# A change to a kernel

A Trainium2 kernel in raw Bass. Each change is traced through the code before it is run; then its result is given, and at the end why.

## The inputs

From the reference program:

~~~python
kernel_name = 'mk_seq_postln_d1_jaxref_r2_eff1e5'
_drawn_inputs = setup_inputs
def setup_inputs(seed: int=0):
    np.random.seed(seed)
    _w = jnp.asarray
    def _L0_attn_setup():
        import jax, jax.numpy as jnp
        import numpy as np
        import math
        NUM_RFS = 512
        DIM = 512
        OUT_DIM = 512
        B, S = (4, 1024)
        def _rfs(xw, ab, AB, gs):
            dot_products = jnp.einsum('...d,rd->...r', xw, ab[:, None] * gs)
            correction = (0.5 * jnp.sum(xw * xw, axis=-1))[..., None] * (ab * ab)
            return 1.0 / math.sqrt(NUM_RFS) * AB * jnp.exp(dot_products - correction)
        key = jax.random.key(seed)
        k1, k2, k3, k4 = jax.random.split(key, 4)
        x = jax.random.normal(k1, (B, S, DIM), dtype=jnp.float32) * 0.03
        input_weights = jax.random.normal(k2, (OUT_DIM, DIM), dtype=jnp.float32) * 0.03
        xis = jax.random.uniform(k3, (NUM_RFS,), dtype=jnp.float32) * 0.5
        proj_matrix = jax.random.normal(k4, (NUM_RFS, DIM), dtype=jnp.float32)
        return {'x': x, 'input_weights': input_weights, 'xis': xis, 'proj_matrix': proj_matrix}
    _L0_attn_in = _L0_attn_setup()
    def _L0_ffn_setup():
        import jax, jax.numpy as jnp
        import numpy as np
        INPUT_SIZE = 512
        OUTPUT_SIZE = 512
        key = jax.random.key(seed)
        kx, kt, kp, ktn, kpn = jax.random.split(key, 5)
        x = jax.random.normal(kx, (8, 1024, INPUT_SIZE), dtype=jnp.float32)
        theta = jax.random.normal(kt, (INPUT_SIZE, OUTPUT_SIZE), dtype=jnp.float32) * 0.02
        phi = jax.random.normal(kp, (INPUT_SIZE, OUTPUT_SIZE), dtype=jnp.float32) * 0.02
        theta_noise = jax.random.normal(ktn, (INPUT_SIZE, OUTPUT_SIZE), dtype=jnp.float32) * 0.01
        phi_noise = jax.random.normal(kpn, (INPUT_SIZE, OUTPUT_SIZE), dtype=jnp.float32) * 0.01
        return {'x': x, 'theta': theta, 'phi': phi, 'theta_noise': theta_noise, 'phi_noise': phi_noise}
    _L0_ffn_in = _L0_ffn_setup()
    _d = {'L0_attn_x': _L0_attn_in['x'], 'L0_attn_input_weights': _L0_attn_in['input_weights'], 'L0_attn_xis': _L0_attn_in['xis'], 'L0_attn_proj_matrix': _L0_attn_in['proj_matrix'], 'L0_ffn_theta': _L0_ffn_in['theta'], 'L0_ffn_phi': _L0_ffn_in['phi'], 'L0_ffn_theta_noise': _L0_ffn_in['theta_noise'], 'L0_ffn_phi_noise': _L0_ffn_in['phi_noise']}
    _x0 = _d['L0_attn_x']
    _d['L0_attn_x'] = jax.random.normal(jax.random.fold_in(jax.random.key(seed), 1), (4, 2048, 512), dtype=_x0.dtype)
    del _x0
    return _d
def setup_inputs(seed=0):
    import zlib
    import numpy as np
    out = dict(_drawn_inputs(seed))
    spreads = {}
    factors = {'L0_ffn_theta': 8.0, 'L0_ffn_theta_noise': 8.0}
    for name, (base, spread) in spreads.items():
        noise = np.random.default_rng([zlib.crc32(name.encode()), seed]).standard_normal(out[name].shape)
        drawn = base * np.exp(spread * noise) if base else spread * noise
        out[name] = jnp.asarray(drawn.astype(out[name].dtype))
    for name, factor in factors.items():
        out[name] = (out[name] * factor).astype(out[name].dtype)
    return out
~~~

## The kernel

This version passes the check below. Parts that the changes do not touch are left out, as marked.

~~~python
from contextlib import ExitStack
import numpy as np
import concourse.bass as bass
from concourse import mybir
P = 128
ALU = mybir.AluOpType
ACT = mybir.ActivationFunctionType
F32 = mybir.dt.float32
F32R = mybir.dt.float32r
EPS = 1e-5
TWO_PI_A = 6.28125
TWO_PI_B = float(np.float32(2 * np.pi - TWO_PI_A))
ROUNDER = 1.5 * 2.0**23
PI_INSIDE = float(np.nextafter(np.float32(np.pi), np.float32(0)))
HALF_PI = float(np.float32(np.pi / 2))
def build(nc, xT, x, wT, xis, gsT, theta, phi, theta_noise, phi_noise, out):
    T, D = x.shape
# ... lines 18 to 21 left out
    C = D // P
    H = C // 2
    Q = H * P
    assert D == R == O == B == C * P and T % (2 * B) == 0 and NB >= 4
# ... lines 26 to 29 left out
    turned_dram = [nc.dram_tensor(f"turned_pair_{p}", (2 * D, P), F32, kind="Internal").ap() for p in range(2)]
    norms_dram = [nc.dram_tensor(f"token_norms_{k}", (B,), F32, kind="Internal").ap() for k in range(2)]
    with ExitStack() as ctx:
        sb = lambda name, shape, dt=F32: ctx.enter_context(nc.sbuf_tensor(name, shape, dt))
# ... lines 34 to 38 left out
        sem = lambda name: ctx.enter_context(nc.semaphore(name))
# ... lines 40 to 47 left out
        x_tok = sb("x_tok", [P, 2, C, D])
        F_hi = sb("F_hi", [P, C, B], F32R)
        F_lo, F_raw = sb_two_views("F_lo", [P, C, B])
        z = sb("z", [P, C, D])
# ... lines 52 to 55 left out
        late = sb("late", [P, 8, D])
        parts = late.rearrange("p (q t i) d -> p q i t d", q=2, i=2)
        turned_squares = [late[:, 4 * p + 2:4 * p + 4] for p in range(2)]
        o_tile = sb("o_tile", [P, 2, D])
        unused = sb("unused", [P, D])
# ... lines 61 to 69 left out
        squares = [
            [expo[:, 0, :], expo[:, 1, :], late[:, 4, :], late[:, 5, :]],
            [o_tile[:, 0, :], o_tile[:, 1, :], late[:, 6, :], late[:, 7, :]],
# ... lines 73 to 86 left out
        mv = sb("mv", [P, C, 2])
        neg_mean1 = sb("neg_mean1", [P, C])
# ... lines 89 to 132 left out
        neg_mean2_made, shift2_made, damp_made = sem("neg_mean2_made"), sem("shift2_made"), sem("damp_made")
# ... lines 134 to 139 left out
        mix_done, y_made, stats_made, mv_made = sem("mix_done"), sem("y_made"), sem("stats_made"), sem("mv_made")
        z_made, neg_mean1_made, first_var_made = sem("z_made"), sem("neg_mean1_made"), sem("first_var_made")
# ... lines 142 to 144 left out
        var2_made, rstd2_made, out_made = sem("var2_made"), sem("rstd2_made"), sem("out_made")
# ... lines 146 to 152 left out
        PLAIN = 2
# ... lines 154 to 160 left out
        MOVED = NB - 1 - PLAIN
# ... lines 162 to 164 left out
        def joins_done(b, p, order, *names):
            return 2 * JOINS * (b - PLAIN) + JOINS * p + JOIN_CREDIT + max(order.index(name) for name in names) + 1
# ... lines 167 to 179 left out
        def _(sp):
# ... lines 181 to 193 left out
            def store_out(b, j):
                sp.wait_ge(out_made, C * b + j + 1)
                sp.dma_start(out_tiles[b][j], o_tile[:, j % 2, :]).then_inc(out_stored[j % 2], 16)
            def store_squares(b, p):
                sp.wait_ge(squares_turned, 2 * (b - PLAIN) + p + 1)
# ... lines 199 to 202 left out
            def fetch_halves(b, p):
                sp.wait_ge(squares_stored[p], 64 * (b - PLAIN + 1))
# ... lines 205 to 227 left out
            def step(b, slot, ahead, first=False, moved=False):
# ... lines 229 to 237 left out
                if ahead:
                    sp.wait_ge(y_made, C * (b + 1))
# ... lines 240 to 249 left out
            sp.wait_ge(y_made, C * 2)
# ... lines 251 to 268 left out
                sp.wait_ge(out_stored[k], STORE_CREDIT + 16 * NB * C // 2)
        @block.gpsimd
        def _(pool):
            pool.memset(norm_col[:, :, :], 0.0).then_inc(columns_cleared, 1)
            pool.memset(neg_half[:, :], -0.5).then_inc(exponent_set, 1)
            pool.memset(eps[:, :], EPS).then_inc(exponent_set, 1)
            pool.memset(minus_one[:, :], -1.0).then_inc(exponent_set, 1)
            pool.memset(ident[:, :], 0.0).then_inc(ident_made, 1)
            pool.wait_ge(ident_made, 1)
            pool.affine_select(out=ident[:, :], in_=ident[:, :], compare_op=ALU.not_equal, fill=1.0,
                               base=0, pattern=[[-1, P]], channel_multiplier=1).then_inc(ident_made, 1)
            for c in range(C):
                pool.wait_ge(wT_hi_made, c + 1)
                pool.tensor_tensor(turned(zT_lo, c), z[:, c, :], turned(zT_hi, c).bitcast(F32), ALU.subtract).then_inc(wT_lo_made, 1)
            def add_noise(buf, c, noise, loaded, n):
                pool.wait_ge(loaded[c], 16)
                pool.dma_start(buf[:, c, :], by_chunk(noise)[:, c, :], accum_op=ALU.add).then_inc(noise_added[n + c], 16)
            steps = 0
            def count_turns(angles, whole_turns, c, n, offset):
                nonlocal steps
                angle, turns = angles[:, c, :], whole_turns[:, c, :]
                pool.wait_ge(noise_added[n + c], 16)
                if offset:
                    pool.tensor_scalar(angle, angle, offset, 1.0, ALU.add, ALU.mult).then_inc(trig_step, 1)
                    steps += 1
                    pool.wait_ge(trig_step, steps)
                pool.tensor_scalar(turns, angle, 1.0 / (2 * np.pi), ROUNDER, ALU.mult, ALU.add).then_inc(trig_step, 1)
                steps += 1
                pool.wait_ge(trig_step, steps)
                if n:
                    pool.tensor_scalar(turns, turns, -ROUNDER, -TWO_PI_A, ALU.add, ALU.mult).then_inc(turns_made, 1)
                    return
                pool.tensor_scalar(turns, turns, -ROUNDER, -TWO_PI_A, ALU.add, ALU.mult).then_inc(trig_step, 1)
                steps += 1
                pool.wait_ge(trig_step, steps)
                pool.tensor_tensor(angle, angle, turns, ALU.add).then_inc(turns_made, 1)
            for c in range(C):
                add_noise(theta_angle, c, theta_noise, theta_loaded, 0)
            for c in range(C - 1):
                count_turns(theta_angle, theta_turns, c, 0, HALF_PI)
            for c in range(C):
                add_noise(phi_angle, c, phi_noise, phi_loaded, C)
            def root2(b, j):
                n = C * b + j + 1
                pool.wait_ge(mv2_made, n)
                pool.wait_ge(damp_made, 2 * (b + 1))
                pool.tensor_tensor(var_eps2[:, j:j + 1], mv2[:, j, 1:2], damp[:, j:j + 1], ALU.add).then_inc(var2_made, 1)
# ... lines 316 to 322 stand in the diff
            def sum_chunks(k, raw):
                pool.wait_ge(sine_made, 4 * C)
                pool.tensor_tensor(chunk_sums[k], raw[:, 0:H, :], raw[:, H:C, :], ALU.add).then_inc(chunk_sums_made, 1)
                pool.wait_ge(chunk_sums_made, 2 * k + 1)
                pool.tensor_tensor(chunk_sums[k][:, 0, :], chunk_sums[k][:, 0, :], chunk_sums[k][:, 1, :],
                                   ALU.add).then_inc(chunk_sums_made, 1)
            def pair_sum(b, p):
                pool.wait_ge(square_done, 2 * C * b + C * p + C + SQUARE_CREDIT)
                pool.tensor_tensor(parts[:, p, :, 0, :], parts[:, p, :, 0, :], parts[:, p, :, 1, :], ALU.add).then_inc(sum_made, 2)
            def pair_residual2(b, p):
                pool.wait_ge(mag_made, C * b + 2 * p + 2)
                pool.tensor_tensor(parts[:, p, :, 0, :], z[:, 2 * p:2 * p + 2, :], parts[:, p, :, 0, :], ALU.add).then_inc(y2_made, 2)
            def pair_scale2(b, p):
                n = C * b + 2 * p + 2
                both = slice(2 * p, 2 * p + 2)
                pool.wait_ge(mv2_made, n)
                pool.wait_ge(damp_made, 2 * b + 2)
                pool.tensor_tensor(var_eps2[:, both], mv2[:, both, 1], damp[:, both], ALU.add).then_inc(var2_made, 2)
                pool.tensor_tensor(neg_mean2[:, both], mv2[:, both, 0], minus_one[:, :], ALU.mult).then_inc(neg_mean2_made, 2)
                pool.wait_ge(var2_made, n)
                pool.tensor_tensor(rstd2[:, both], var_eps2[:, both], neg_half[:, :], ALU.pow).then_inc(rstd2_made, 2)
                pool.wait_ge(rstd2_made, n)
                pool.wait_ge(neg_mean2_made, n - C)
                pool.tensor_tensor(shift2[:, both], neg_mean2[:, both], rstd2[:, both], ALU.mult).then_inc(shift2_made, 2)
            pool.wait_ge(exponent_set, 3)
            count_turns(theta_angle, theta_turns, 3, 0, HALF_PI)
            pool.wait_ge(squares_made, 2 * C)
            pool.wait_ge(xT_lo_made, C)
            for c in range(C):
                count_turns(phi_angle, phi_turns, c, C, 0.0)
            make_damp(0, first_var_made)
            sum_chunks(0, theta_turns)
# ... lines 355 to 361 stand in the diff
                pair_scale2(b - 1, 0)
                pair_scale2(b - 1, 1)
                make_damp(b, mv_made)
                pair_sum(b, 0)
                pair_residual2(b, 0)
            step(PLAIN, behind_plain=True)
            with pool.Fori(PLAIN + 1, NB) as b:
                step(b)
            pool.wait_ge(square_done, 2 * C * NB + SQUARE_CREDIT - 1)
            pool.tensor_tensor(parts[:, 1, 1, 0, :], parts[:, 1, 1, 0, :], parts[:, 1, 1, 1, :], ALU.add).then_inc(sum_made, 1)
            pool.wait_ge(mag_made, C * NB - 1)
            pool.tensor_tensor(parts[:, 1, 1, 0, :], z[:, 3, :], parts[:, 1, 1, 0, :], ALU.add).then_inc(last_residual_made, 1)
            pair_scale2(NB - 1, 0)
            root2(NB - 1, 2)
            root2(NB - 1, 3)
        @block.scalar
        def _(act):
            act.sem_inc(square_done, SQUARE_CREDIT)
            def sum_square(q, j, slot, k):
                n = C * (q - NORMS_ON_PE) + j
                if not (isinstance(q, int) and n == 0):
                    act.wait_ge(sumsq_done, n)
                nc.scalar.activation(unused[:, :], x_tok[:, slot, j, :], ACT.Square,
                                     accum_out=norm_col[:, k, j:j + 1]).then_inc(sumsq_done, 1)
            def square_columns(q, c, src):
                nc.scalar.activation(squares[q][c], src[:, c, :], ACT.Square).then_inc(squares_made, 1)
            def copy_norms(q):
                act.wait_ge(norm_done, q + 1)
                nc.scalar.activation(norm_bc[:, q % 2, :], norm_ps[q][:, :], ACT.Copy).then_inc(norm_copied, 1)
            def split_hi(b, raw):
                act.wait_ge(xT_loaded, 16 * (b + 1))
                for c in range(C):
                    nc.scalar.activation(xT_hi[:, c, :], raw[:, c, :], ACT.Copy).then_inc(xT_hi_made, 1)
            for c in range(C):
                act.wait_ge(gs_loaded[c], 16)
                nc.scalar.activation(gs_hi[:, c, :], gs_raw[:, c, :], ACT.Copy).then_inc(gs_hi_made, 1)
                act.wait_ge(wT_loaded[c], 16)
                nc.scalar.activation(turned(zT_hi, c), z[:, c, :], ACT.Copy).then_inc(wT_hi_made, 1)
                square_columns(0, c, z)
            act.wait_ge(xis_loaded, 16)
            nc.scalar.activation(AB[:, :], ab[:, :], ACT.Exp).then_inc(AB_made, 1)
            split_hi(0, xT_first)
            for c in range(C):
                square_columns(1, c, xT_first)
            copy_norms(0)
            def weights(j, n):
                k = n % 2
                act.wait_ge(expo_made, n + 1)
                nc.scalar.activation(W_raw[:, k, :], expo[:, k, :], ACT.Exp, scale=ab[:, j:j + 1]).then_inc(exp_done, 2)
                act.wait_ge(exp_done, 2 * (n + 1))
                act.wait_ge(W_scale_made, 1)
                nc.scalar.activation(W_hi[:, j, :], W_raw[:, k, :], ACT.Copy,
                                     scale=W_scale[:, j:j + 1]).then_inc(W_hi_made, 1)
            def features(n, j, k=None):
                exponents = F_raw[:, j, :] if k is None else expo[:, k, :]
                act.wait_ge(expo_made, n + 1)
                nc.scalar.activation(F_hi[:, j, :], exponents, ACT.Exp, scale=ab[:, j:j + 1]).then_inc(exp_done, 1)
                nc.scalar.activation(F_raw[:, j, :], exponents, ACT.Exp, scale=ab[:, j:j + 1]).then_inc(exp_done, 1)
            for n, (q, j) in enumerate(FIRST_EXPONENTS):
                if q == 0:
                    weights(j, n)
                else:
                    if j == 0:
                        copy_norms(1)
                    features(n, j, n % 2)
            act.wait_ge(project_done, 2 * C)
            act.wait_ge(columns_cleared, 1)
            act.wait_ge(x_loaded[1], 16)
            for j in range(C):
                sum_square(2, j, 1, 0)
            split_hi(1, xT_second)
            def sine(angles, raw, c, hi, n):
                act.wait_ge(angle_made, n + c + 1)
                nc.scalar.activation(hi, angles[:, c, :], ACT.Sin).then_inc(sine_made, 1)
                nc.scalar.activation(raw[:, c, :], angles[:, c, :], ACT.Sin).then_inc(sine_made, 1)
            def cosine(c):
                sine(theta_angle, theta_turns, c, cos_hi[:, c, :], 0)
# ... lines 439 to 444 stand in the diff
                    nc.scalar.activation(turned(zT_hi, j), turn_ps[j % 2][:, :], ACT.Copy).then_inc(zT_hi_made, 1)
                def square(j, part):
                    act.wait_ge(phase_done, PHASE_ORDER_FIRST.index((j, part)) + 1)
                    nc.scalar.activation((re2_first, im2_first)[part][:, j, :], first_phase_ps[part][j][:, :],
                                         ACT.Square).then_inc(square_done, 1)
# ... lines 450 to 461 stand in the diff
                        act.wait_ge(first_var_made, j)
# ... lines 463 to 469 stand in the diff
                token_variance(0)
                round_turned(2)
                cosine(1)
                token_variance(1)
                round_turned(3)
                token_variance(2)
                cosine(2)
                token_variance(3)
                act.wait_ge(x_loaded[0], 16 * 2)
                sum_square(3, 0, 0, 1)
                sum_square(3, 1, 0, 1)
                cosine(3)
                sum_square(3, 2, 0, 1)
                for c in range(C):
                    sine(phi_angle, phi_turns, c, sine_chunk(c, True), C)
                    if c == 0:
                        sum_square(3, 3, 0, 1)
                act.wait_ge(sine_made, 4 * C)
                features(2 * C, 0, 0)
                square(0, 0)
                features(2 * C + 1, 1, 1)
                square(1, 0)
                features(2 * C + 2, 2)
                features(2 * C + 3, 3)
                square(2, 0)
                square(3, 0)
                square(0, 1)
                square(1, 1)
                square(2, 1)
                magnitude(0)
                magnitude(1)
                square(3, 1)
                act.wait_ge(xT_loaded, 16 * 3)
                round_columns(0)
                magnitude(2)
                round_columns(1)
                magnitude(3)
            def pair_roots(b, p):
                act.wait_ge(sum_made, C * b + 2 * p + 2)
                nc.scalar.activation(parts[:, p, :, 0, :], parts[:, p, :, 0, :], ACT.Sqrt).then_inc(mag_made, 2)
            def norm2(b, j):
                p, i = j // 2, j % 2
                act.wait_ge(shift2_made, C * (b - 1) + j + 1)
                act.wait_ge(out_stored[i], 32 * b + 16 * p + STORE_CREDIT)
                nc.scalar.activation(o_tile[:, i, :], parts[:, p, i, 0, :], ACT.Identity, scale=rstd2[:, j:j + 1],
                                     bias=shift2[:, j:j + 1]).then_inc(out_made, 1)
            def second_step():
                b = 1
                def round_centred(n, hi, raw):
                    act.wait_ge(centred, H * (n + 1))
                    nc.scalar.activation(hi, raw, ACT.Copy).then_inc(centred_hi_made, 1)
# ... lines 521 to 537 stand in the diff
                        act.wait_ge(out_made, 2 * part + (j - 2) + 1)
                    act.wait_ge(phase_done, 2 * C * b + use + 1)
                    nc.scalar.activation(parts[:, j // 2, j % 2, part, :], token_ps[use % 4][:, :],
                                         ACT.Square).then_inc(square_done, 1)
                def round_sums(name):
                    k = QUARTER_SUMS.index(name)
                    both = slice(H * k, H * k + H)
                    act.wait_ge(sums_made, SUMS_ORDER.index(name) + 1)
                    nc.scalar.activation(T_hi[:, both, :], plain_T_lo[:, both, :], ACT.Copy).then_inc(sums_hi_made, 1)
                square(0, 0)
                act.wait_ge(x_loaded[1], 16 * 2)
                sum_square(b + 3, 0, 1, 0)
                sum_square(b + 3, 1, 1, 0)
                square(1, 0)
                round_sums("T1")
                round_sums("T3")
                square(0, 1)
                sum_square(b + 3, 2, 1, 0)
                sum_square(b + 3, 3, 1, 0)
                square(1, 1)
                round_sums("T2")
                round_sums("T4")
                square(2, 0)
                act.wait_ge(xT_loaded, 16 * (b + 3))
                round_columns(0)
                pair_roots(b, 0)
                square(3, 0)
                round_columns(1)
                square(2, 1)
                square(3, 1)
            def step(b, pair, slot, more, ahead):
                s = b - PLAIN
                order = QUARTER_ORDER if more else QUARTER_ORDER_LAST
                join_order = JOIN_ORDER if more else JOIN_ORDER_LAST
                def round_halves(p):
                    act.wait_ge(halves_landed[p], 48 * (s + 1))
                    nc.scalar.activation(zT_hi[:, p, 0:3 * Q], zT_raw[:, p, 0:3 * Q], ACT.Copy).then_inc(halves_hi_made, 1)
                def round_first(p):
                    act.wait_ge(turn_done, C * PLAIN + 2 * p + 1)
                    nc.scalar.activation(zT_hi[:, p, 0:2 * Q], turn_ps[0][:, :], ACT.Copy).then_inc(halves_hi_made, 1)
                def round_second(p):
                    act.wait_ge(turn_done, C * PLAIN + 2 * p + 2)
                    nc.scalar.activation(zT_raw[:, p, 6 * Q:7 * Q], turn_ps[1][:, 0:Q], ACT.Copy).then_inc(halves_hi_made, 1)
                    nc.scalar.activation(zT_hi[:, p, 2 * Q:3 * Q], turn_ps[1][:, Q:2 * Q], ACT.Copy).then_inc(halves_hi_made, 1)
                def round_half_sums(p):
                    act.wait_ge(half_sums_made, 8 * s + 4 * p + 4)
                    nc.scalar.activation(zT_hi[:, p, 3 * Q:7 * Q], zT_raw[:, p, 3 * Q:7 * Q],
                                         ACT.Copy).then_inc(half_sums_hi_made, 1)
                def copy_first(p):
                    act.wait_ge(quarter_done, 2 * QUARTERS * s + QUARTERS * p + order.index("M1") + 1)
                    from_bank = (QUARTER_PS[p] if more else QUARTER_PS_LAST)["M1"]
                    nc.scalar.activation(parts[:, p, 0, 0, :], from_bank[:, :], ACT.Copy).then_inc(first_copied, 1)
                def square_tile(p, i):
                    act.wait_ge(joined, joins_done(b, p, join_order, *(("C11", "C12"), ("C21", "C22"))[i]))
                    nc.scalar.activation(parts[:, p, i, :, :], parts[:, p, i, :, :], ACT.Square).then_inc(square_done, 2)
# ... lines 593 to 597 left out
                if more:
# ... lines 599 to 601 left out
                    features(C * (b + 2), 0, 0)
                    round_halves(0)
                    features(C * (b + 2) + 1, 1, 1)
                    round_half_sums(0)
                    features(C * (b + 2) + 2, 2, 0)
                    features(C * (b + 2) + 3, 3, 1)
# ... lines 608 to 638 left out
                def square_part(name, i, part):
                    act.wait_ge(joined, joins_done(b, 1, join_order, name))
                    nc.scalar.activation(parts[:, 1, i, part, :], parts[:, 1, i, part, :], ACT.Square).then_inc(square_done, 1)
# ... lines 642 to 658 left out
        def _(pe):
# ... lines 660 to 716 left out
            def plain_turn(b, j):
                if b == 0:
                    pe.wait_ge(z_made, j + 1)
                else:
                    pe.wait_ge(y_made, C * b + j + 1)
# ... lines 722 to 725 left out
            def turn(b, j):
                pe.wait_ge(y_made, C * b + j + 1)
                if j >= 2:
                    pe.wait_ge(half_sums_made, 8 * (b - PLAIN) + 4)
# ... lines 730 to 736 left out
            def first_step():
# ... lines 738 to 754 left out
                pe.wait_ge(y_made, C)
# ... lines 756 to 767 left out
            def second_step():
# ... lines 769 to 793 left out
                for use, (j, part) in enumerate(PHASE_ORDER):
                    pe.wait_ge(centred_lo_made, H * (part + 1))
                    pe.wait_ge(zT_made, C * b + j + 1 + TURN_CREDIT)
                    if use < 4:
                        pe.wait_ge(y_made, C * b + use + 1)
# ... lines 799 to 818 left out
            def pair_products(b, p):
                s = b - PLAIN
                o = lambda name: QUARTER_PS[p][name][:, :]
                for name in QUARTER_ORDER:
                    if name == "M1":
                        pe.wait_ge(halves_lo_made, 2 * s + p + 1)
                        if p == 0:
                            pe.wait_ge(y_made, C * b + 1)
# ... lines 827 to 829 left out
                    if name == "M6":
                        pe.wait_ge(half_sums_lo_made, 2 * s + p + 1)
                        if p == 0:
                            pe.wait_ge(y_made, C * b + 2)
# ... lines 834 to 836 left out
                    if name == "M7":
                        if p == 0:
                            pe.wait_ge(y_made, C * b + 3)
# ... lines 840 to 842 left out
                    if name == "M5":
                        if p == 0:
                            pe.wait_ge(y_made, C * b + 4)
# ... lines 846 to 866 left out
            def last_pair_products(b, p):
                s = b - PLAIN
                o = lambda name: QUARTER_PS_LAST[name][:, :]
                for name in QUARTER_ORDER_LAST:
                    if name == "M1":
                        pe.wait_ge(halves_lo_made, 2 * MOVED + 2 * p + 1)
                        if p == 0:
                            pe.wait_ge(y_made, C * b + 1)
# ... lines 875 to 877 left out
                    if name == "M6":
                        pe.wait_ge(half_sums_lo_made, 2 * s + p + 1)
                        if p == 0:
                            pe.wait_ge(y_made, C * b + 2)
# ... lines 882 to 884 left out
                    if name == "M7":
                        if p == 0:
                            pe.wait_ge(y_made, C * b + 3)
# ... lines 888 to 890 left out
                    if name == "M5":
                        if p == 0:
                            pe.wait_ge(y_made, C * b + 4)
# ... lines 894 to 943 left out
            step(PLAIN, behind_plain=True)
            with pe.Fori(PLAIN + 1, NB - 1) as b:
# ... lines 946 to 948 left out
        def _(dve):
# ... lines 950 to 1006 left out
            steps = 0
            def reduce_angle(angles, whole_turns, c, n):
                nonlocal steps
                dve.wait_ge(turns_made, n + c + 1)
                if n:
                    tt(angles[:, c, :], angles[:, c, :], whole_turns[:, c, :], ALU.add).then_inc(angle_step, 1)
                    steps += 1
                    dve.wait_ge(angle_step, steps)
                stt(out=angles[:, c, :], in0=whole_turns[:, c, :], scalar=TWO_PI_B / TWO_PI_A, in1=angles[:, c, :],
                    op0=ALU.mult, op1=ALU.add).then_inc(angle_step, 1)
                steps += 1
                dve.wait_ge(angle_step, steps)
                ts(angles[:, c, :], angles[:, c, :], PI_INSIDE, -PI_INSIDE, ALU.min, ALU.max).then_inc(angle_made, 1)
            def split_cosine(c):
                dve.wait_ge(sine_made, 2 * (c + 1))
                lower(cos_lo[:, c, :], theta_turns[:, c, :], cos_hi[:, c, :]).then_inc(cos_made, 1)
            def split_sine(c):
                dve.wait_ge(sine_made, 2 * (C + c + 1))
                lower(sine_chunk(c, False), phi_turns[:, c, :], sine_chunk(c, True)).then_inc(sin_made, 1)
            def turn_norms(q, k):
                dve.wait_ge(sumsq_done, C * (q - NORMS_ON_PE + 1))
                nc.vector.transpose(norm_row[:, k, :], norm_col[:, k, :]).then_inc(norms_turned, 1)
            turn_norms(2, 0)
            for c in range(C):
                split_lo(1, c, xT_second)
            def halves(n, j, src, src_made, st, st_made):
                dve.wait_ge(src_made, n)
                nc.vector.bn_stats(st[:, j, :], src).then_inc(st_made, 1)
            def moments(j, st, m, m_made):
                nc.vector.bn_aggr(m[:, j, :], st[:, j, :]).then_inc(m_made, 1)
            def normalise(n, j, dst, src, root_made, m, root, dst_made):
                dve.wait_ge(root_made, n)
                ts(dst, src, m[:, j, 0:1], root[:, j:j + 1], ALU.subtract, ALU.mult).then_inc(dst_made, 1)
            def first_residual2(j):
                dve.wait_ge(mag_made, j + 1)
                tt(mag_first[:, j, :], z[:, j, :], mag_first[:, j, :], ALU.add).then_inc(y2_made, 1)
            def first_stats2(j):
                halves(j + 1, j, mag_first[:, j, :], y2_made, stats2, stats2_made)
            def first_moments2(j):
                dve.wait_ge(stats2_made, j + 1)
                moments(j, stats2, mv2, mv2_made)
            def first_norm2(j):
                dve.wait_ge(out_stored[j % 2], 16 * (j // 2) + STORE_CREDIT)
                normalise(j + 1, j, o_tile[:, j % 2, :], mag_first[:, j, :], rstd2_made, mv2, rstd2, out_made)
            def residual1(b, slot, j):
                dve.wait_ge(mix_done, C * b + j + 1)
                tt(z[:, j, :], token_ps[j][:, :], x_tok[:, slot, j, :], ALU.add).then_inc(y_made, 1)
# ... lines 1054 to 1060 stand in the diff
                dve.wait_ge(neg_mean1_made, j + 1)
                ts(z[:, j, :], z[:, j, :], neg_mean1[:, j:j + 1], None, ALU.add).then_inc(z_made, 1)
            def split_turned(b, j):
                dve.wait_ge(zT_hi_made, C * b + j + 1)
                lower(turned(zT_lo, j), turn_ps[j % 2][:, :], turned(zT_hi, j)).then_inc(zT_made, 1)
            def next_exponent(b, slot, j, banks=project_ps + project_ps):
                if j >= 2:
                    dve.wait_ge(exp_done, 2 * (C * (b + 2) + j - 1))
                exponent(C * (b + 2) + j, j, slot, banks[j], expo[:, j % 2, :])
            def pair_stats2(b, p, i):
                dve.wait_ge(y2_made, C * b + 2 * p + 2)
                nc.vector.bn_stats(stats2[:, 2 * p + i, :], parts[:, p, i, 0, :]).then_inc(stats2_made, 1)
            def pair_stats2_made(b, p):
                dve.wait_ge(stats2_made, C * b + 2 * p + 2)
            def pair_moments2(p):
                for i in range(2):
                    moments(2 * p + i, stats2, mv2, mv2_made)
            def split_columns(b, h):
                both = slice(H * h, H * h + H)
                dve.wait_ge(xT_hi_made, C * b + H * h + H)
                lower(xT_lo[:, both, :], xT_raw[:, both, :], xT_hi[:, both, :]).then_inc(xT_lo_made, H)
            def split_feature_pair(n, h):
                both = slice(H * h, H * h + H)
                dve.wait_ge(exp_done, 2 * (n + 1))
                lower(F_lo[:, both, :], F_raw[:, both, :], F_hi[:, both, :]).then_inc(F_made, H)
            def first_step():
                b, slot = 0, 0
                dve.wait_ge(x_loaded[slot], 16)
                residual1(b, slot, 0)
                residual1(b, slot, 1)
                take_mean(0)
                residual1(b, slot, 2)
                reduce_angle(theta_angle, theta_turns, 0, 0)
                take_mean(1)
                residual1(b, slot, 3)
                dve.wait_ge(norms_loaded, 16)
                next_exponent(b, slot, 0)
                split_turned(b, 0)
                take_mean(2)
                take_mean(3)
                next_exponent(b, slot, 1)
                reduce_angle(theta_angle, theta_turns, 1, 0)
                split_turned(b, 1)
                split_cosine(0)
                split_turned(b, 2)
                reduce_angle(theta_angle, theta_turns, 2, 0)
                split_turned(b, 3)
# ... lines 1108 to 1110 left out
                reduce_angle(phi_angle, phi_turns, 0, C)
                split_cosine(3)
                reduce_angle(phi_angle, phi_turns, 1, C)
                split_sine(0)
                reduce_angle(phi_angle, phi_turns, 2, C)
                split_sine(1)
                reduce_angle(phi_angle, phi_turns, 3, C)
                split_sine(2)
                turn_norms(3, 1)
                split_sine(3)
                for j in range(2, C):
                    exponent(2 * C + j, j, slot, project_ps[j % 2], F_raw[:, j, :])
                split_features(2 * C, 0)
                split_features(2 * C + 1, 1)
                split_features(2 * C + 2, 2)
                split_features(2 * C + 3, 3)
                def add_squares(j):
                    dve.wait_ge(square_done, C + j + 1 + SQUARE_CREDIT)
                    tt(re2_first[:, j, :], re2_first[:, j, :], im2_first[:, j, :], ALU.add).then_inc(sum_made, 1)
                add_squares(0)
                add_squares(1)
                add_squares(2)
                first_residual2(0)
                first_residual2(1)
                add_squares(3)
            def second_step():
                b, slot = 1, 1
                dve.wait_ge(x_loaded[slot], 16)
                def centre(k):
                    raw = (theta_turns, phi_turns)[k]
                    dve.wait_ge(mean_done, k + 1)
                    for c in range(C):
                        stt(out=raw[:, c, :], in0=turn_ps[k][:, :], scalar=-1.0 / D, in1=raw[:, c, :],
                            op0=ALU.mult, op1=ALU.add).then_inc(centred, 1)
                def split_centred(n, lo, raw, hi):
                    dve.wait_ge(centred_hi_made, n + 1)
                    lower(lo, raw, hi).then_inc(centred_lo_made, 1)
                for j in range(2):
                    dve.wait_ge(y2_made, j + 1)
                    residual1(b, slot, j)
                split_columns(2, 0)
                split_columns(2, 1)
                centre(0)
                first_residual2(2)
                dve.wait_ge(y2_made, 3)
                residual1(b, slot, 2)
                centre(1)
# ... lines 1158 to 1181 stand in the diff
                split_turned(b, 2)
                next_exponent(b, slot, 3)
# ... lines 1184 to 1192 stand in the diff
                first_moments2(1)
                split_features(C * (b + 2) + 3, 3)
                upper_cos, lower_cos, upper_sin, lower_sin = [plain_T_lo[:, H * k:H * k + H, :] for k in range(4)]
                T1, T4, T3, T2 = upper_cos, lower_cos, upper_sin, lower_sin
# ... lines 1197 to 1202 stand in the diff
                tt(T2, lower_sin, T1, ALU.subtract).then_inc(sums_made, 1)
                dve.wait_ge(sums_made, 3)
                tt(T4, lower_cos, T2, ALU.subtract).then_inc(sums_made, 1)
                first_stats2(2)
                first_stats2(3)
                first_moments2(2)
                first_moments2(3)
                def split_sums(name):
                    k = QUARTER_SUMS.index(name)
                    both = slice(H * k, H * k + H)
                    dve.wait_ge(sums_hi_made, SUMS_ORDER.index(name) + 1)
                    lower(T_lo[:, both, :], plain_T_lo[:, both, :], T_hi[:, both, :]).then_inc(T_made, 1)
                split_sums("T1")
                pair_sum(b, 0)
                split_sums("T3")
                turn_norms(b + 3, 0)
                first_norm2(2)
                first_norm2(3)
                split_sums("T2")
                pair_residual2(b, 0)
                split_sums("T4")
                pair_sum(b, 1)
                split_columns(b + 2, 0)
            def pair_sum(b, p):
                dve.wait_ge(square_done, 2 * C * b + C * p + C + SQUARE_CREDIT)
                tt(parts[:, p, :, 0, :], parts[:, p, :, 0, :], parts[:, p, :, 1, :], ALU.add).then_inc(sum_made, 2)
            def pair_residual2(b, p):
                dve.wait_ge(mag_made, C * b + 2 * p + 2)
                tt(parts[:, p, :, 0, :], z[:, 2 * p:2 * p + 2, :], parts[:, p, :, 0, :], ALU.add).then_inc(y2_made, 2)
            def step(b, pair, slot, more, ahead, behind_plain=False):
                s = b - PLAIN
                order = QUARTER_ORDER if more else QUARTER_ORDER_LAST
                join_order = JOIN_ORDER if more else JOIN_ORDER_LAST
                def turn_squares(p):
                    both = slice(2 * p, 2 * p + 2)
                    dve.wait_ge(y_made, C * b + 2 * p + 2)
                    nc.vector.transpose(turned_squares[p], z[:, both, :]).then_inc(squares_turned, 1)
                def sum_halves(p, A11, A12, A21, A22):
                    n = 8 * s + 4 * p
                    S1, S2, S3, S4 = [zT_raw[:, p, (3 + k) * Q:(4 + k) * Q] for k in range(4)]
                    tt(S1, A22, A21, ALU.add).then_inc(half_sums_made, 1)
                    tt(S3, A11, A21, ALU.subtract).then_inc(half_sums_made, 1)
                    dve.wait_ge(half_sums_made, n + 1)
                    tt(S2, S1, A11, ALU.subtract).then_inc(half_sums_made, 1)
                    dve.wait_ge(half_sums_made, n + 3)
                    tt(S4, A12, S2, ALU.subtract).then_inc(half_sums_made, 1)
# ... lines 1249 to 1299 left out
                if behind_plain:
# ... lines 1301 to 1308 left out
                    stats1(b, 0)
                    pair_moments2(0)
                    stats1_made(b, 0)
                    dve.wait_ge(damp_made, 2 * b - 1)
                    moments1(0)
                else:
# ... lines 1315 to 1318 left out
                    stats1(b, 0)
                    stats1_made(b, 0)
                    residual1(b, slot, 1)
                    moments1(0)
                if more:
# ... lines 1324 to 1330 left out
                    stats1(b, 1)
                    pair_moments2(1)
                    stats1_made(b, 1)
                    residual1(b, slot, 3)
                    moments1(1)
                    turn_squares(1)
                    stats1(b, 2)
                    stats1_made(b, 2)
                    stats1(b, 3)
                    moments1(2)
                    stats1_made(b, 3)
                    dve.wait_ge(norms_loaded, 16 * (b + 2 - NORMS_ON_PE + 1))
                    next_exponent(b, slot, 0, wide_project_ps)
                    moments1(3)
# ... lines 1345 to 1375 left out
                stats1(b, 1)
                stats1_made(b, 1)
                pair_residual2(b - 1, 1)
                moments1(1)
# ... lines 1380 to 1384 left out
                stats1(b, 2)
                stats1_made(b, 2)
                split_first(0)
                moments1(2)
                residual1(b, slot, 3)
                split_second(0)
                stats1(b, 3)
                stats1_made(b, 3)
                moments1(3)
# ... lines 1394 to 1415 left out
            for slot in range(2):
                step(PLAIN + slot, 1, slot, True, True, behind_plain=(slot == 0))
# ... lines 1418 to 1461 left out
~~~

## The check

Each version is built for the chip and then run in the instruction-level simulator with its race detector on. The run must end, and the outputs must be finite and agree with the reference within bounds. A version can fail by a data race, a semaphore race, a deadlock, NaN or inf, wrong values, a read of memory that it has not written, or a refusal by the build. The simulator fills memory that was never written with NaN and refuses most reads of bytes that still belong to an earlier tile.

## Change 1, to the kernel above

~~~diff
--- before.py
+++ after.py
@@ -316,7 +316,7 @@
                 pool.wait_ge(var2_made, n)
                 pool.tensor_tensor(rstd2[:, j:j + 1], var_eps2[:, j:j + 1], neg_half[:, 0:1], ALU.pow).then_inc(rstd2_made, 1)
             def make_damp(b, var_made):
-                pool.wait_ge(var_made, C * b if var_made is mv_made else C)
+                pool.wait_ge(var_made, C * (b - 1) if var_made is mv_made else C * (b + 1))
                 pool.tensor_tensor(damp[:, :], mv[:, :, 1], eps[:, :], ALU.add).then_inc(damp_made, 1)
                 pool.wait_ge(damp_made, 2 * b + 1)
                 pool.tensor_tensor(damp[:, :], damp[:, :], eps[:, :], ALU.mult).then_inc(damp_made, 1)
@@ -355,7 +355,7 @@
             sum_chunks(1, phi_turns)
             for j in range(C):
                 root2(0, j)
-            make_damp(1, mv_made)
+            make_damp(1, first_var_made)
             def step(b, behind_plain=False):
                 if not behind_plain:
                     pair_sum(b - 1, 1)
@@ -439,6 +439,13 @@
             def round_columns(h):
                 both = slice(H * h, H * h + H)
                 nc.scalar.activation(xT_hi[:, both, :], xT_raw[:, both, :], ACT.Copy).then_inc(xT_hi_made, H)
+            def token_mean(b, j, scale):
+                n = C * b + j
+                act.wait_ge(y_made, n + 1)
+                if n:
+                    act.wait_ge(neg_mean1_made, n)
+                nc.scalar.activation(o_tile[:, 0, :], z[:, j, :], ACT.Copy, scale=scale,
+                                     accum_out=neg_mean1[:, j:j + 1]).then_inc(neg_mean1_made, 1)
             def first_step():
                 def round_turned(j):
                     act.wait_ge(turn_done, j + 1)
@@ -450,12 +457,6 @@
                 def magnitude(j):
                     act.wait_ge(sum_made, j + 1)
                     nc.scalar.activation(mag_first[:, j, :], re2_first[:, j, :], ACT.Sqrt).then_inc(mag_made, 1)
-                def token_mean(j):
-                    act.wait_ge(y_made, j + 1)
-                    if j:
-                        act.wait_ge(neg_mean1_made, j)
-                    nc.scalar.activation(o_tile[:, 0, :], z[:, j, :], ACT.Copy, scale=-1.0 / D,
-                                         accum_out=neg_mean1[:, j:j + 1]).then_inc(neg_mean1_made, 1)
                 def token_variance(j):
                     act.wait_ge(z_made, j + 1)
                     if j:
@@ -463,7 +464,7 @@
                     nc.scalar.activation(o_tile[:, 1, :], z[:, j, :], ACT.Square, scale=float(D)**-0.5,
                                          accum_out=mv[:, j, 1:2]).then_inc(first_var_made, 1)
                 for j in range(C):
-                    token_mean(j)
+                    token_mean(0, j, -1.0 / D)
                 round_turned(0)
                 cosine(0)
                 round_turned(1)
@@ -521,17 +522,34 @@
                 def round_turned(j):
                     act.wait_ge(turn_done, C * b + j + 1)
                     nc.scalar.activation(turned(zT_hi, j), turn_ps[j % 2][:, :], ACT.Copy).then_inc(zT_hi_made, 1)
+                def second_variance(j):
+                    n = C * b + j
+                    act.wait_ge(neg_mean1_made, n + 1)
+                    act.wait_ge(first_var_made, n)
+                    act.wait_ge(damp_made, 1)
+                    nc.scalar.activation(o_tile[:, 1, :], z[:, j, :], ACT.Square, scale=float(D)**-0.5,
+                                         bias=neg_mean1[:, j:j + 1], accum_out=mv[:, j, 1:2]).then_inc(first_var_made, 1)
+                root_scale = -float(D)**-1.5
+                token_mean(b, 0, root_scale)
+                token_mean(b, 1, root_scale)
                 round_centred(0, cos_hi[:, 0:H, :], theta_turns[:, 0:H, :])
                 round_centred(1, cos_hi[:, H:C, :], theta_turns[:, H:C, :])
+                second_variance(0)
                 round_turned(0)
                 round_centred(2, zT_hi[:, :, 4 * Q:6 * Q], phi_turns[:, 0:H, :])
                 round_centred(3, low_sin_hi[:, :, :], phi_turns[:, H:C, :])
                 features(C * (b + 2), 0, 0)
                 round_turned(1)
                 features(C * (b + 2) + 1, 1, 1)
-                for j in range(2, C):
-                    round_turned(j)
-                    features(C * (b + 2) + j, j, j % 2)
+                second_variance(1)
+                round_turned(2)
+                features(C * (b + 2) + 2, 2, 0)
+                token_mean(b, 2, root_scale)
+                token_mean(b, 3, root_scale)
+                round_turned(3)
+                features(C * (b + 2) + 3, 3, 1)
+                second_variance(2)
+                second_variance(3)
                 def square(j, part):
                     use = PHASE_ORDER.index((j, part))
                     if j >= 2:
@@ -1054,7 +1072,7 @@
             def stats1(b, j):
                 halves(C * b + j + 1, j, z[:, j, :], y_made, stats, stats_made)
             def stats1_made(b, j):
-                dve.wait_ge(stats_made, C * (b - 1) + j + 1)
+                dve.wait_ge(stats_made, C * (b - PLAIN) + j + 1)
             def moments1(j):
                 moments(j, stats, mv, mv_made)
             def take_mean(j):
@@ -1158,24 +1176,14 @@
                 first_residual2(3)
                 dve.wait_ge(y2_made, 4)
                 residual1(b, slot, 3)
-                stats1(b, 0)
-                stats1_made(b, 0)
-                dve.wait_ge(damp_made, 1)
-                moments1(0)
                 dve.wait_ge(norms_loaded, 32)
                 next_exponent(b, slot, 0)
                 split_centred(0, cos_lo[:, 0:H, :], theta_turns[:, 0:H, :], cos_hi[:, 0:H, :])
                 split_turned(b, 0)
-                stats1(b, 1)
-                stats1_made(b, 1)
-                moments1(1)
                 next_exponent(b, slot, 1)
                 split_centred(1, cos_lo[:, H:C, :], theta_turns[:, H:C, :], cos_hi[:, H:C, :])
                 split_features(C * (b + 2), 0)
                 split_turned(b, 1)
-                stats1(b, 2)
-                stats1_made(b, 2)
-                moments1(2)
                 next_exponent(b, slot, 2)
                 split_centred(2, zT_lo[:, :, 4 * Q:6 * Q], phi_turns[:, 0:H, :], zT_hi[:, :, 4 * Q:6 * Q])
                 split_features(C * (b + 2) + 1, 1)
@@ -1184,9 +1192,6 @@
                 split_centred(3, low_sin_lo[:, :, :], phi_turns[:, H:C, :], low_sin_hi[:, :, :])
                 split_features(C * (b + 2) + 2, 2)
                 split_turned(b, 3)
-                stats1(b, 3)
-                stats1_made(b, 3)
-                moments1(3)
                 first_stats2(0)
                 first_stats2(1)
                 first_moments2(0)
@@ -1197,6 +1202,7 @@
                 tt(T1, upper_sin, upper_cos, ALU.subtract).then_inc(sums_made, 1)
                 dve.wait_ge(sums_made, 1)
                 tt(T3, lower_sin, upper_sin, ALU.subtract).then_inc(sums_made, 1)
+                dve.wait_ge(first_var_made, 2 * C)
                 first_norm2(0)
                 first_norm2(1)
                 dve.wait_ge(sums_made, 2)
~~~

### Trace

1. The diff in order.
   - `make_damp` thresholds: `mv_made` at `C * (b - 1)`, any other semaphore at `C * (b + 1)`.
   - `make_damp(1, ...)` on Pool now waits on `first_var_made`.
   - `token_mean(b, j, scale)` is lifted out of ScalarE's `first_step`. It touches `z`, `o_tile[:, 0]`, `neg_mean1`, `neg_mean1_made`; the first-step call passes `-1.0 / D`.
   - ScalarE `second_step` gains four `token_mean` and four `second_variance` (`o_tile[:, 1]`, `mv[:, j, 1]`, `first_var_made`), and the loop over `j = 2, 3` is unrolled.
   - `stats1_made` counts from `PLAIN`.
   - VectorE `second_step` loses `stats1`, `stats1_made`, `moments1` and the `damp_made` 1 wait, and gains `dve.wait_ge(first_var_made, 2 * C)`.

2. Counts, with C = 4 and PLAIN = 2. `make_damp(0, first_var_made)` waits 4, as before. `make_damp(1, first_var_made)` waits 8: four increments from `token_variance`, four from `second_variance`. `make_damp(2, mv_made)` waits 4. The printed `moments1` calls now start at b = 2, and give 4 there, so `4 * (b - 1)` is met at b = 2, 8 at b = 3, and 4(NB - 2) at the last trip. `stats1_made(2, j)` waits j + 1 and `stats1_made(3, j)` waits j + 5, matching `stats_made` without the four of b = 1. The counts agree.

3. Values. `root_scale` is -D^-1.5, so the sum is -D^-0.5 times the mean. `Square` of D^-0.5 * z plus that bias is (z - mean)^2 / D, and its row sum is the variance. That is what `damp` reads from `mv[:, :, 1]`. The mean slot `mv[:, j, 0]` is no longer filled for b = 1. Who reads it? The printed readers of `mv` are `make_damp` (slot 1); the norm paths read `mv2`. Does a second use of `accum_out` add to the stored value? `neg_mean1` has no printed clear before its first use, and `sum_square(b + 3, ..., 1, 0)` reuses column set 0 of `norm_col` without a clear, so it overwrites. The Trainium skill's ScalarE page allows scale and bias as immediates or `[128,1]` pointers, with the accumulator output; both activations are legal on SBUF operands.

4. Can `token_mean(1, 0)` overwrite `neg_mean1[:, 0]` while VectorE's `take_mean(0)` still reads it? `take_mean` increments `z_made`, and ScalarE's own `token_variance(j)` did `act.wait_ge(z_made, j + 1)` up to 4 earlier. Closed for all four columns.

5. `o_tile[:, 0]` as the discard output. n = 4 waits `neg_mean1_made` 4, so the write by `token_mean(0, 3)` is complete; n = 5, 6, 7 wait 5, 6, 7. For `o_tile[:, 1]`, `second_variance(j)` waits `first_var_made` 4 + j, so the preceding writer is complete. The same wait covers `mv[:, j, 1]` against `token_variance(j)`. Reading `neg_mean1[:, j]` is covered by `act.wait_ge(neg_mean1_made, n + 1)`: 5, 6, 7, 8. The old squares held in `o_tile` were already overwritten in the first step after `copy_norms(1)`.

6. Does VectorE's `first_norm2(0)` write `o_tile[:, 0]` against these? It follows `dve.wait_ge(first_var_made, 2 * C)`, which is 8. Reaching 8 means `second_variance(3)` finished, and that instruction waited `neg_mean1_made` 8, so all discard writes are done for both halves. `first_norm2(1)` follows the same wait. Store reads of `o_tile` wait for `out_made`, which starts later.

7. `mv` against Pool. `second_variance` waits `damp_made` 1, the first add of `make_damp(0)`, which read `mv[:, :, 1]`. At b = 2, `moments1(0)` follows `dve.wait_ge(damp_made, 2 * b - 1)` = 3, the first add of `make_damp(1)`, itself behind `first_var_made` 8. So VectorE's write is ordered behind ScalarE's writes and Pool's read. The lines for the other branch (1315 to 1318) are left out and not altered.

8. `z`. ScalarE reads `z[:, j]` after `y_made` 5 to 8, the matching `residual1(1, j)`. The next writer is `residual1(2, j)`, issued after VectorE waited `first_var_made` 8, so the reads are over.

9. Waits that left with the removed block: VectorE's own `y_made` and `stats_made` waits, and its `damp_made` 1 wait. `pair_residual2(1, 0)` on VectorE reads `z` written by VectorE itself, and the Trainium skill's VectorE page warns that the DRAIN does not make such a read safe. Is it still ordered? It follows the `first_var_made` 8 wait, and ScalarE had waited `y_made` 8 before that; its `mag_made` 6 wait also comes from ScalarE after that point. Ordered. The lost `damp_made` 1 wait served `mv` only, covered in step 7.

10. Deadlock at ScalarE's new head. `token_mean(1, 1)` needs `y_made` 6. VectorE reaches `residual1(1, 1)` before `split_columns` and `centre(0)`; the old first ScalarE instruction needed `centred` 2, later in the same VectorE order. So nothing earlier depends on the new waits. `second_variance(0)` needs `damp_made` 1, from Pool after `first_var_made` 4, already produced. `token_mean(1, 3)` needs `y_made` 8, from `residual1(b, slot, 3)`, issued before `next_exponent(b, slot, 0)`, which earlier `features` calls already needed.

11. Deadlock at VectorE's 8. ScalarE must pass `round_turned(3)` and `features(C * (b + 2) + 3, 3, 1)`. Their exponents come from `next_exponent(b, slot, 3)`, ahead of the wait on VectorE, and `split_turned` calls precede it as well. ScalarE's `square` waits on `out_made` and `phase_done`, and `round_sums` on `sums_made`, stand after `second_variance(3)`. `first_norm2(0)` needs `root2(0, 0)`, which Pool runs before `make_damp(1, ...)`, so Pool's wait for 8 blocks nothing needed here. No cycle.

12. Semaphore races: `neg_mean1_made` and `first_var_made` are incremented by ScalarE alone, each increment behind a wait for the previous count. Thresholds 4 and 8 can be met by one history only. The unrolled `features` calls use `k` 0 and 1, as `j % 2` gave, and `round_turned` keeps its order.

13. No fault was found in the printed lines. The riskiest new access is the discard write to `o_tile` in the second step beside VectorE's `first_norm2`, closed by `dve.wait_ge(first_var_made, 2 * C)`. The residual risk lies in left-out lines that might count `mv_made` or `stats_made`. The forecast is a pass.

Verdict before the run: it passes the check (chance of passing: 88 in 100).

### Result

The version passed the check. It also gave the right result on a Trainium2 chip.

## Why change 1 passed

A near version failed with a data race:

~~~text
RaceCondition: Single-core race (core 0)
WRITE(o_tile) without proper synchronization with prior op WRITE(o_tile) which is Activation instruction #125, but this WRITE is only synchronized with Activation instructions through #123.
Prior Instruction I-831 : ACT Activation wait:S[damp_made]>=1 out=[dt.float32@o_tile_set+512:[[1024, 128], [1, 512]], dt.float32@mv_set+7:[[8, 128], [1, 1]]] in=[dt.float32@z_set+1536:[[2048, 128], [1, 512]], dt.float32@neg_mean1_set+3:[[4, 128], [1, 1]], 0.04419417382415922, 0] func=ActivationFunctionType.Square  update:S[first_var_made]++1
[cut]
~~~

From that version to this one:

~~~diff
--- before.py
+++ after.py
@@ -1203,4 +1203,5 @@
                 dve.wait_ge(sums_made, 1)
                 tt(T3, lower_sin, upper_sin, ALU.subtract).then_inc(sums_made, 1)
+                dve.wait_ge(first_var_made, 2 * C)
                 first_norm2(0)
                 first_norm2(1)
~~~

The easiest place to break is `o_tile`. `second_variance(3)` writes its discarded squares to `o_tile[:, 1, :]` on ScalarE. Soon after, VectorE's `first_norm2(1)` writes the same bytes. The wait inside `first_norm2`, on `out_stored`, covers stores only, and its `rstd2_made` wait says nothing about the second step's squares.

The near version lacks only `dve.wait_ge(first_var_made, 2 * C)`. Its message gives the earlier write as I-831. Offset +512 is slot 1 of `o_tile`, `mv_set+7` is `mv[:, 3, 1]`, and `neg_mean1_set+3` is column 3, so it is `second_variance(3)`, Activation #125. The later write is not named; it is likely `first_norm2(1)`. It was synchronized only through #123, likely the last activation of `features(C * (b + 2) + 3, 3, 1)`, which `split_features(C * (b + 2) + 3, 3)` had waited for. The two variances issued after it were uncovered.

With the line, VectorE waits for 8: four increments from `token_variance` and four from `second_variance`. `second_variance(3)` itself waited for `neg_mean1_made` 8, so the writes of `token_mean` to slot 0 are complete too. The deciding rule, shown by the message, is that two engines' writes to the same bytes need a semaphore between them; the overview page of the Trainium skill likewise says engines synchronize only through semaphores. The near version on a chip: not run.

The trace in hindsight. The forecast was right. Step 6 decided it: it put both `first_norm2` writes behind the wait for 8 and followed that to `neg_mean1_made` 8. Step 13 named that access and that line, and the near version's message confirms them for slot 1. Step 3 inferred, from reuse without a clear, that `accum_out` overwrites; the correct values support this. Steps 10 and 11 relied in part on PE lines left out; the finished run settles the doubt about a deadlock. The doubt in step 13 about unseen uses of `mv_made` or `stats_made` is settled for this check and for the chip run.

To carry over. When statistics move to another engine and discard their full-size output into a buffer that a different engine writes next, check that the later writer waits for the last discarding instruction, not just for the results and stores it already waited for.
